# A change to a kernel

A Trainium2 kernel in Tile for eight cores. Each change is traced through the code before it is run; then its result is given, and at the end why.

## The inputs

From the reference program:

~~~python
kernel_name = 'mk_seq_postln_d1_jaxref_r8_bbdcb9'
~~~

The reference program's inputs, by name, type and shape, before any split over the cores:

~~~text
L0_attn_x: bfloat16 [1, 1024, 256]
L0_attn_wq: bfloat16 [2048, 256]
L0_attn_wk: bfloat16 [512, 256]
L0_attn_wv: bfloat16 [512, 256]
L0_attn_wo: bfloat16 [256, 2048]
L0_attn_q_gamma: bfloat16 [128]
L0_attn_k_gamma: bfloat16 [128]
L0_ffn_sw1: bfloat16 [2, 256, 176]
L0_ffn_sb1: bfloat16 [2, 176]
L0_ffn_sw2: bfloat16 [2, 176, 256]
L0_ffn_sb2: bfloat16 [2, 256]
L0_ffn_rw1: bfloat16 [32, 256, 176]
L0_ffn_rb1: bfloat16 [32, 176]
L0_ffn_rw2: bfloat16 [32, 176, 256]
L0_ffn_rb2: bfloat16 [32, 256]
L0_ffn_router_w: bfloat16 [256, 32]
L0_ffn_router_b: bfloat16 [32]
~~~

## The kernel

This version passes the check below.

~~~python
from contextlib import ExitStack
import concourse.bass as bass
import concourse.tile as tile
from concourse import mybir
BF = mybir.dt.bfloat16
F16 = mybir.dt.float16
F32 = mybir.dt.float32
ACT = mybir.ActivationFunctionType
ALU = mybir.AluOpType
AX = mybir.AxisListType
ENG = mybir.EngineType
T = 1024
D = 256
HD = 128
NB = 8
NE = 32
HID = 176
RT = 44
NT = 47
CAP = 50.0
EPS_QK = 1e-6
EPS_LN = 1e-5
GROUPS = [list(range(8))]
ORDER = [3, 7, 6, 5, 4, 2, 1, 0]
def input_shard_spec():
    r = ("core_a", "core_b", "hbm")
    kv = ("core_a", "core_b")
    return {
        "L0_attn_wq": (r, None),
        "L0_attn_wk": (kv, None),
        "L0_attn_wv": (kv, None),
        "L0_attn_wo": (None, r),
    }
def kernel(tc, ins, outs):
    nc = tc.nc
    x = ins["L0_attn_x"][0]
    wq, wk, wv, wo = (ins["L0_attn_" + n] for n in ("wq", "wk", "wv", "wo"))
    qg, kg = ins["L0_attn_q_gamma"], ins["L0_attn_k_gamma"]
    sw1, sb1, sw2, sb2 = (ins["L0_ffn_" + n] for n in ("sw1", "sb1", "sw2", "sb2"))
    rw1, rb1, rw2, rb2 = (ins["L0_ffn_" + n] for n in ("rw1", "rb1", "rw2", "rb2"))
    rtw, rtb = ins["L0_ffn_router_w"], ins["L0_ffn_router_b"]
    out = outs[0][0]
    mm = nc.tensor.matmul
    act = nc.scalar.activation
    V = nc.vector
    G = nc.gpsimd
    S = nc.sync
    with ExitStack() as top:
        cp = top.enter_context(tc.sbuf_pool(name="const", bufs=1))
        wp = top.enter_context(tc.sbuf_pool(name="work", bufs=2))
        sp = top.enter_context(tc.sbuf_pool(name="small", bufs=4))
        x_sb = cp.tile([128, NB, D], BF, name="x_sb")
        wqk_sb = cp.tile([128, 4, D], BF, name="wqk_sb")
        wo_sb = cp.tile([128, 2, D], BF, name="wo_sb")
        gam = cp.tile([128, 2], BF, name="gam")
        x_own = cp.tile([128, D], BF, name="x_own")
        xr = x.rearrange("(b p) d -> p b d", p=128)
        S.dma_start(out=x_sb[:, 0:2, :], in_=xr[:, 0:2, :])
        nc.scalar.dma_start(out=wqk_sb[:, 2, :], in_=wk[:, :])
        S.dma_start(out=x_sb[:, 2:4, :], in_=xr[:, 2:4, :])
        nc.scalar.dma_start(out=wqk_sb[:, 0:2, :], in_=wq.rearrange("(h p) d -> p h d", p=128))
        S.dma_start(out=x_sb[:, 4:6, :], in_=xr[:, 4:6, :])
        nc.scalar.dma_start(out=wqk_sb[:, 3, :], in_=wv[:, :])
        S.dma_start(out=x_sb[:, 6:8, :], in_=xr[:, 6:8, :])
        S.dma_start(out=gam[:, 0:1], in_=qg.rearrange("(p o) -> p o", o=1))
        S.dma_start(out=gam[:, 1:2], in_=kg.rearrange("(p o) -> p o", o=1))
        S.dma_start(out=wo_sb[:], in_=wo.rearrange("(c p) h -> p c h", p=128))
        pid = S.partition_id()
        S.dma_start(out=x_own[:], in_=x.rearrange("(p s) d -> s p d", s=8)[bass.ds(pid, 1), :, :].rearrange("o p d -> (o p) d"))
        b1m = cp.tile([128, 3, 128], BF, name="b1m")
        G.memset(b1m[:], 0.0)
        rbt = rb1.rearrange("e h -> (e h)").rearrange("(t p) -> t p", p=128)
        for r in range(4):
            for v in range(3):
                t0 = 16 * v + 4 * r
                if t0 < RT:
                    S.dma_start(out=b1m[32 * r:32 * r + 4, v, :], in_=rbt[t0:t0 + 4, :])
        sbf = sb1.rearrange("e h -> (e h)")
        S.dma_start(out=b1m[96:98, 2, :], in_=sbf[0:256].rearrange("(t p) -> t p", p=128))
        S.dma_start(out=b1m[98:99, 2, 0:96], in_=sbf[256:352].rearrange("(o p) -> o p", o=1))
        b2r = cp.tile([32, D], BF, name="b2r")
        S.dma_start(out=b2r[:], in_=rb2[:, :])
        b2s = cp.tile([2, D], BF, name="b2s")
        S.dma_start(out=b2s[:], in_=sb2[:, :])
        rw_b = cp.tile([128, 2, NE], BF, name="rw_b")
        S.dma_start(out=rw_b[:], in_=rtw.rearrange("(k p) e -> p k e", p=128))
        rb_b = cp.tile([1, NE], BF, name="rb_b")
        S.dma_start(out=rb_b[:], in_=rtb.rearrange("(o e) -> o e", o=1))
        w1 = cp.tile([128, 2, NE * HID], BF, name="w1")
        w1s = cp.tile([128, 2, 2 * HID], BF, name="w1s")
        w2 = cp.tile([128, NT, D], BF, name="w2")
        w1v = w1.rearrange("p k (e h) -> p k e h", h=HID)
        r1v = rw1.rearrange("e (k p) h -> p k e h", p=128)
        for k in range(2):
            S.dma_start(out=w1s[:, k, :].rearrange("p (e h) -> p e h", h=HID),
                        in_=sw1.rearrange("e (k p) h -> p k e h", p=128)[:, k, :, :])
        for e0 in range(0, NE, 16):
            for k in range(2):
                S.dma_start(out=w1v[:, k, e0:e0 + 16, :], in_=r1v[:, k, e0:e0 + 16, :])
        s2v = sw2.rearrange("e r d -> (e r) d")
        S.dma_start(out=w2[:, 44:46, :], in_=s2v[0:256, :].rearrange("(t p) d -> p t d", p=128))
        S.dma_start(out=w2[0:96, 46, :], in_=s2v[256:352, :])
        r2v = rw2.rearrange("e r d -> (e r) d").rearrange("(t p) d -> p t d", p=128)
        for t0 in range(0, RT, 11):
            S.dma_start(out=w2[:, t0:t0 + 11, :], in_=r2v[:, t0:t0 + 11, :])
        id_b = cp.tile([128, 128], BF, name="id_b")
        id_h = cp.tile([128, 128], F16, name="id_h")
        id_f = cp.tile([128, 128], F32, name="id_f")
        maskl = cp.tile([128, 128], BF, name="maskl")
        maskp = cp.tile([128, 128], F16, name="maskp")
        ones_b = cp.tile([128, 128], BF, name="ones_b")
        ind = cp.tile([128, 4, 128], BF, name="ind")
        sel = cp.tile([128, 3, 4, 128], BF, name="sel")
        sel_f = sel.rearrange("p v c q -> p v (c q)")
        rw_f = cp.tile([128, 2, NE], F32, name="rw_f")
        rb_f = cp.tile([1, NE], F32, name="rb_f")
        gg = cp.tile([128, 1], F32, name="gg")
        epsq = cp.tile([128, 1], F32, name="epsq")
        epsk = cp.tile([128, 1], F32, name="epsk")
        epsl = cp.tile([128, 1], F32, name="epsl")
        half2 = cp.tile([2, 128], BF, name="half2")
        ones_f = cp.tile([1, 128], F32, name="ones_f")
        warm = cp.tile([128, 512], BF, name="warm")
        xT = cp.tile([128, 2, T], BF, name="xT")
        wT = cp.tile([128, 2, 4, 128], BF, name="wT")
        woT = cp.tile([128, 2, D], BF, name="woT")
        qT = cp.tile([128, 2, T], BF, name="qT")
        kT = cp.tile([128, T], BF, name="kT")
        v_sb = cp.tile([128, NB, 128], BF, name="v_sb")
        cq = cp.tile([128, 2, NB], F32, name="cq")
        recv = cp.tile([128, 8, D], BF, name="recv")
        def affine(o, pattern, cmp, fill, base, cm):
            G.affine_select(out=o, in_=o, pattern=pattern, compare_op=cmp, fill=fill, base=base, channel_multiplier=cm)
        def sel_pieces():
            for r in range(4):
                yield ind[32 * r:32 * r + 4], [[1, 4], [0, 128]], ALU.is_equal, 0.0, 0, -1
            for r in range(4):
                o = sel_f[32 * r:32 * r + 32]
                yield o, [[2048, 3], [1, 512]], ALU.is_ge, 0.0, 512 * r, -HID
                yield o, [[-2048, 3], [-1, 512]], ALU.is_ge, 0.0, HID - 1 - 512 * r, HID
        with tc.collective(replica_groups=GROUPS, shared_outs=[recv[:]], sems=1) as cc, \
                tc.manual_schedule(engines={ENG.PE, ENG.Activation, ENG.DVE, ENG.Pool}), ExitStack() as work:
            V.memset(warm[:], 0.0)
            V.memset(id_b[:], 1.0)
            V.memset(epsq[:], EPS_QK * HD * CAP * CAP)
            V.memset(epsk[:], EPS_QK)
            V.memset(epsl[:], EPS_LN)
            V.memset(maskl[:], 0.0)
            V.memset(maskp[:], 0.0)
            V.memset(ones_b[:], 1.0)
            V.memset(id_h[:], 1.0)
            V.memset(id_f[:], 1.0)
            V.memset(half2[:], 0.5)
            V.memset(ones_f[:], 1.0)
            affine(id_b[:], [[-1, 128]], ALU.is_equal, 0.0, 0, 1)
            affine(id_h[:], [[-1, 128]], ALU.is_equal, 0.0, 0, 1)
            affine(maskl[:], [[-1, 128]], ALU.is_ge, -1e30, 0, 1)
            affine(maskp[:], [[-1, 128]], ALU.is_ge, -1000.0, 0, 1)
            affine(id_f[:], [[-1, 128]], ALU.is_equal, 0.0, 0, 1)
            G.memset(ind[:], 1.0)
            G.memset(sel[:], 1.0)
            pieces = sel_pieces()
            def acopy(o, i):
                act(o, i, ACT.Copy)
            nc.scalar.preload_act_table_set("natural_log_exp_and_others")
            pre = tc.psum_pool(name="pp", bufs=1)
            pp = pre.__enter__()
            def pbank(shape, dt):
                return pp.tile(shape, dt, name="b", bufs=6)
            wps = pp.tile([128, 512], F32, name="k", bufs=2)
            for _ in range(4):
                mm(wps[:], lhsT=warm[:, 0:128], rhs=warm[:], start=True, stop=True)
            sqk = cp.tile([128, T], BF, name="sqk")
            sqq = cp.tile([128, 2, T], BF, name="sqq")
            lnk = cp.tile([128, T], F32, name="lnk")
            rkb = cp.tile([128, T], F32, name="rkb")
            lnq = cp.tile([128, 2, NB], F32, name="lnq")
            def x_transpose(b0, copy):
                ps = pbank([128, 2, 256], BF)
                for k in range(2):
                    for j in range(2):
                        nc.tensor.transpose(ps[:, k, 128 * j:128 * j + 128], x_sb[:, b0 + j, 128 * k:128 * k + 128], id_b[:])
                copy(xT[:, :, 128 * b0:128 * b0 + 256], ps[:])
            def w_transpose(j0, n, copy):
                ps = pbank([128, 2, n, 128], BF)
                for k in range(2):
                    for j in range(n):
                        nc.tensor.transpose(ps[:, k, j, :], wqk_sb[:, j0 + j, 128 * k:128 * k + 128], id_b[:])
                copy(wT[:, :, j0:j0 + n, :], ps[:])
            def cs(c):
                return slice(512 * c, 512 * c + 512)
            def proj(c, j):
                ps = pp.tile([128, 512], F32, name="k", bufs=2) if j == 2 else pbank([128, 512], F32)
                for k in range(2):
                    mm(ps[:], lhsT=wT[:, k, j, :], rhs=xT[:, k, cs(c)], start=(k == 0), stop=(k == 1))
                return ps
            def k_sum(c):
                ps = pbank([128, 512], F32)
                mm(ps[:], lhsT=ones_b[:], rhs=sqk[:, cs(c)], start=True, stop=True)
                return ps
            def k_ln(c):
                act(lnk[:, cs(c)], ss_ps[c][:], ACT.Ln, bias=epsk[:], scale=1.0 / HD)
            def k_exp(c):
                act(rkb[:, cs(c)], lnk[:, cs(c)], ACT.Exp, scale=-0.5)
            def k_scale(c):
                V.scalar_tensor_tensor(kT[:, cs(c)], k_ps[c][:], gg[:], rkb[:, cs(c)], op0=ALU.mult, op1=ALU.mult)
            def q_square(c, h, eng):
                eng.tensor_tensor(sqq[:, h, cs(c)], qT[:, h, cs(c)], qT[:, h, cs(c)], op=ALU.mult)
            def q_ss(c, h):
                for j in range(4 * c, 4 * c + 4):
                    mm(ss_q[:, h, j:j + 1], lhsT=sqq[:, h, 128 * j:128 * j + 128], rhs=ones_b[:, 0:1], start=True, stop=True)
            k_ps, ss_ps = {}, {}
            x_transpose(0, V.tensor_copy)
            w_transpose(2, 1, V.tensor_copy)
            x_transpose(2, acopy)
            w_transpose(0, 2, V.tensor_copy)
            x_transpose(4, V.tensor_copy)
            x_transpose(6, V.tensor_copy)
            k_ps[0] = proj(0, 2)
            act(sqk[:, cs(0)], k_ps[0][:], ACT.Square)
            w_transpose(3, 1, V.tensor_copy)
            V.tensor_tensor(gg[:], gam[:, 0:1], gam[:, 1:2], op=ALU.mult)
            q00 = proj(0, 0)
            V.tensor_copy(qT[:, 0, cs(0)], q00[:])
            q_square(0, 0, G)
            k_ps[1] = proj(1, 2)
            act(sqk[:, cs(1)], k_ps[1][:], ACT.Square)
            q01 = proj(0, 1)
            V.tensor_copy(qT[:, 1, cs(0)], q01[:])
            q_square(0, 1, G)
            ss_ps[0] = k_sum(0)
            k_ln(0)
            q10 = proj(1, 0)
            acopy(qT[:, 0, cs(1)], q10[:])
            q11 = proj(1, 1)
            V.tensor_copy(qT[:, 1, cs(1)], q11[:])
            ss_ps[1] = k_sum(1)
            k_exp(0)
            k_ln(1)
            q_square(1, 0, V)
            q_square(1, 1, V)
            k_exp(1)
            k_scale(0)
            v_ps = [pbank([128, 4, 128], F32), pbank([128, 4, 128], F32)]
            def v_proj(c):
                for j in range(4 * c, 4 * c + 4):
                    for k in range(2):
                        mm(v_ps[c][:, j % 4, :], lhsT=xT[:, k, 128 * j:128 * j + 128], rhs=wT[:, k, 3, :], start=(k == 0), stop=(k == 1))
            ss_q = pbank([128, 2, NB], F32)
            v_proj(0)
            q_ss(0, 0)
            q_ss(0, 1)
            q_ss(1, 0)
            q_ss(1, 1)
            act(lnq[:], ss_q[:], ACT.Ln, bias=epsq[:], scale=CAP * CAP)
            act(cq[:], lnq[:], ACT.Exp, scale=-0.5)
            nc.scalar.preload_act_table(ACT.Tanh)
            k_scale(1)
            v_proj(1)
            for c in range(2):
                V.tensor_copy(v_sb[:, 4 * c:4 * c + 4, :], v_ps[c][:])
            ps = pbank([128, 2, 2, 128], BF)
            for h in range(2):
                for c in range(2):
                    nc.tensor.transpose(ps[:, h, c, :], wo_sb[:, c, 128 * h:128 * h + 128], id_b[:])
            V.tensor_copy(woT[:].rearrange("p h d -> p (h d)"), ps[:].rearrange("p h c d -> p (h c d)"))
            pre.__exit__(None, None, None)
            pa = work.enter_context(tc.psum_pool(name="pa", bufs=1))
            def bank(name, shape, dt):
                return pa.tile(shape, dt, name=name, bufs=2 if name == "tp" else 1)
            for _ in range(4):
                affine(*next(pieces))
            (rsem,) = cc.sems
            total = 0
            st = {}
            def scores(i, h):
                n = 128 * (i + 1)
                if h == 0:
                    st[i] = dict(t=wp.tile([128, 2, T], F16, name="t_", bufs=4))
                s = pa.tile([128, T], F32, name="s", bufs=2)
                for c0 in range(0, n, 512):
                    c1 = min(n, c0 + 512)
                    mm(s[:, c0:c1], lhsT=qT[:, h, 128 * i:128 * i + 128], rhs=kT[:, c0:c1], start=True, stop=True)
                mm(s[:, n - 128:n], lhsT=id_b[:], rhs=maskl[:], start=False, stop=True, skip_group_check=True)
                act(st[i]["t"][:, h, 0:n], s[:, 0:n], ACT.Tanh, scale=cq[:, h, i:i + 1])
            def rowmax(i):
                n = 128 * (i + 1)
                t_ = st[i]["t"]
                m = st[i]["m"] = sp.tile([128, 2], F32, name="m")
                src, w, f = t_, n, 0
                while w >= 256 and f < 3:
                    dst = wp.tile([128, 2, w // 2], F16, name="fold%d" % f)
                    V.tensor_tensor(dst[:], src[:, :, 0:w // 2], src[:, :, w // 2:w], op=ALU.max)
                    src, w, f = dst, w // 2, f + 1
                V.tensor_reduce(m[:], src[:, :, 0:w], axis=AX.X, op=ALU.max, negate=True)
            def shift(i):
                n = 128 * (i + 1)
                t_, m = st[i]["t"], st[i]["m"]
                V.tensor_scalar(t_[:, 0, 0:n], t_[:, 0, 0:n], m[:, 0:1], None, op0=ALU.add)
                if i >= 2:
                    G.tensor_scalar(t_[:, 1, 0:n], t_[:, 1, 0:n], 1.0, m[:, 1:2], op0=ALU.mult, op1=ALU.add)
                else:
                    V.tensor_scalar(t_[:, 1, 0:n], t_[:, 1, 0:n], m[:, 1:2], None, op0=ALU.add)
            def probs(i, h):
                d = st[i]
                if h == 0:
                    d["p"] = wp.tile([128, 2, NB, 128], BF, name="pT", bufs=3)
                for j0 in range(0, i + 1, 4):
                    j1 = min(i + 1, j0 + 4)
                    tp = bank("tp", [128, 4, 128], F32)
                    for j in range(j0, j1):
                        mm(tp[:, j - j0, :], lhsT=d["t"][:, h, 128 * j:128 * j + 128], rhs=id_h[:], start=True, stop=(j < i))
                        if j == i:
                            mm(tp[:, j - j0, :], lhsT=maskp[:], rhs=id_h[:], start=False, stop=True)
                    act(d["p"][:, h, j0:j1, :], tp[:, 0:j1 - j0, :], ACT.Exp, scale=CAP)
            def pv(i):
                d = st[i]
                d["o"] = bank("o", [128, 260], F32)
                for j in range(i + 1):
                    mm(d["o"][:, 0:256], lhsT=v_sb[:, j, :], rhs=d["p"][:, :, j, :], start=(j == 0), stop=(j == i))
                for h in range(2):
                    for j in range(i + 1):
                        mm(d["o"][:, 256 + h:257 + h], lhsT=d["p"][:, h, j, :], rhs=ones_b[:, 0:1], start=(j == 0), stop=(j == i))
            def out_t(i):
                d = st[i]
                d["oT"] = wp.tile([128, 2, 128], BF, name="oT")
                V.tensor_copy(d["oT"][:].rearrange("p h q -> p (h q)"), d["o"][:, 0:256])
                d["rs"] = sp.tile([128, 2], F32, name="rs")
                V.reciprocal(d["rs"][:], d["o"][:, 256:258])
            def out_p(i):
                d = st[i]
                pr = bank("misc", [128, 2, D], F32)
                for h in range(2):
                    mm(pr[:, h, :], lhsT=d["oT"][:, h, :], rhs=woT[:, h, :], start=True, stop=True)
                tmp = wp.tile([128, D], F32, name="tmp")
                V.tensor_scalar(tmp[:], pr[:, 0, :], d["rs"][:, 0:1], None, op0=ALU.mult)
                part = wp.tile([128, D], BF, name="part", bufs=8)
                V.scalar_tensor_tensor(part[:], pr[:, 1, :], d["rs"][:, 1:2], tmp[:], op0=ALU.mult, op1=ALU.add)
                return cc.remote_dma_broadcast_einops(recv[16 * i:16 * i + 16], part[:], remote_sem=rsem, rearrange="R (a S) c -> S a R c")
            def nth(k):
                return ORDER[k] if 0 <= k < NB else None
            for k in range(NB + 3):
                pt, pm, pe, po = nth(k), nth(k - 1), nth(k - 2), nth(k - 3)
                if pe is not None:
                    probs(pe, 0)
                if pt is not None:
                    scores(pt, 0)
                if po is not None:
                    pv(po)
                if pe is not None:
                    probs(pe, 1)
                if pt is not None:
                    scores(pt, 1)
                if pm is not None:
                    rowmax(pm)
                if po is not None:
                    out_t(po)
                if pm is not None:
                    shift(pm)
                if po is not None:
                    total += out_p(po)
                if k >= 1:
                    for pc in [p for _, p in zip(range(2), pieces)]:
                        affine(*pc)
            nc.scalar.preload_act_table_set("natural_log_exp_and_others")
            G.tensor_copy(rw_f[:], rw_b[:])
            G.tensor_copy(rb_f[:], rb_b[:])
            cc.wait_inc(rsem, total, acquire=[recv[:]])
        def layernorm(src_ps, dst):
            bs = sp.tile([128, 6], F32, name="bs")
            V.bn_stats(bs[:], src_ps)
            mv = sp.tile([128, 2], F32, name="mv")
            V.bn_aggr(mv[:], bs[:])
            lnv = sp.tile([128, 1], F32, name="lnv")
            act(lnv[:], mv[:, 1:2], ACT.Ln, bias=epsl[:])
            rstd = sp.tile([128, 1], F32, name="rstd")
            act(rstd[:], lnv[:], ACT.Exp, scale=-0.5)
            V.tensor_scalar(dst, src_ps, mv[:, 0:1], rstd[:], op0=ALU.subtract, op1=ALU.mult)
        with tc.psum_pool(name="pb", bufs=1) as pb, tc.manual_schedule(engines={ENG.PE, ENG.Activation, ENG.DVE}):
            def bank(shape, dt):
                return pb.tile(shape, dt, name="bank", bufs=7)
            acc = pb.tile([128, D], F32, name="y")
            mm(acc[:], lhsT=id_b[:], rhs=x_own[:], start=True, stop=False)
            for r in range(8):
                mm(acc[:], lhsT=id_b[:], rhs=recv[:, r, :], start=False, stop=(r == 7))
            x1 = cp.tile([128, D], F32, name="x1")
            layernorm(acc[:], x1[:])
            xt_ps = bank([128, 2, 128], F32)
            for k in range(2):
                nc.tensor.transpose(xt_ps[:, k, :], x1[:, 128 * k:128 * k + 128], id_f[:])
            xf = cp.tile([128, 2, 128], F32, name="xf")
            xb = cp.tile([128, 2, 128], BF, name="xb")
            act(xb[:], xt_ps[:], ACT.Copy)
            V.tensor_copy(xf[:], xt_ps[:])
            hr = cp.tile([128, 48, 128], BF, name="hr")
            hg = cp.tile([128, RT, 128], BF, name="hg")
            hps = {}
            def bias(us):
                for u in us:
                    v, r = divmod(u, 4)
                    hps[u] = bank([128, 4, 128], F32)
                    mm(hps[u][:], lhsT=b1m[32 * r:32 * r + 4, v, :], rhs=ind[32 * r:32 * r + 4], start=True, stop=False, skip_group_check=True)
            def up(u):
                nt = 4 if u < 11 else 3
                for c in range(nt):
                    t = 4 * u + c
                    if u < 11:
                        src, c0, mr = w1, 128 * t, 128
                    else:
                        src, c0 = w1s, 128 * c
                        mr = min(128, 2 * HID - c0)
                    for k in range(2):
                        mm(hps[u][0:mr, c, :], lhsT=src[:, k, c0:c0 + mr], rhs=xb[:, k, :], start=False, stop=(k == 1), skip_group_check=True)
                act(hr[:, 4 * u:4 * u + nt, :], hps[u][:, 0:nt, :], ACT.Relu, scale=1.0 if u < 11 else 0.5)
            gps = {}
            def gates(us):
                for u in us:
                    gps[u] = bank([128, 4, 128], F32)
                for c in range(4):
                    for u in us:
                        v, r = divmod(u, 4)
                        mm(gps[u][:, c, :], lhsT=sel[32 * r:32 * r + 32, v, c, :], rhs=gT[32 * r:32 * r + 32, :], start=True, stop=True)
            def gate_mul(u):
                V.tensor_tensor(hg[:, 4 * u:4 * u + 4, :], hr[:, 4 * u:4 * u + 4, :], gps[u][:], op=ALU.mult)
            def down(u, last=False):
                nt = 4 if u < 11 else 3
                for c in range(nt):
                    t = 4 * u + c
                    rows = 96 if t == 46 else 128
                    src = hg if u < 11 else hr
                    mm(y[:], lhsT=src[0:rows, t, :], rhs=w2[0:rows, t, :], start=False, stop=(last and c == nt - 1))
            lg = bank([128, NE], F32)
            mm(lg[:], lhsT=ones_f[:], rhs=rb_f[:], start=True, stop=False)
            for k in range(2):
                mm(lg[:], lhsT=xf[:, k, :], rhs=rw_f[:, k, :], start=False, stop=(k == 1))
            y = pb.tile([128, D], F32, name="y")
            bias([11, 0, 1, 2])
            mm(y[:], lhsT=half2[:], rhs=b2s[:], start=True, stop=False)
            up(11)
            mm(y[:], lhsT=id_f[:], rhs=x1[:], start=False, stop=False)
            v8 = sp.tile([128, 8], F32, name="v8")
            V.max(out=v8[:], in_=lg[:])
            ls = sp.tile([128, NE], F32, name="ls")
            V.tensor_scalar(ls[:], lg[:], v8[:, 0:1], None, op0=ALU.subtract)
            t6 = sp.tile([128, 1], F32, name="t6")
            V.tensor_tensor(t6[:], v8[:, 5:6], v8[:, 0:1], op=ALU.subtract)
            up(0)
            ex = sp.tile([128, NE], F32, name="ex")
            act(ex[:], ls[:], ACT.Exp)
            gw = sp.tile([128, NE], F32, name="gw")
            gs = sp.tile([128, 1], F32, name="gs")
            V.scalar_tensor_tensor(gw[:], ls[:], t6[:], ex[:], op0=ALU.is_ge, op1=ALU.mult, accum_out=gs[:])
            gr = sp.tile([128, 1], F32, name="gr")
            V.reciprocal(gr[:], gs[:])
            g4 = sp.tile([128, 4, NE], BF, name="g4")
            V.tensor_scalar(g4[:], gw[:].unsqueeze(1).to_broadcast([128, 4, NE]), gr[:], None, op0=ALU.mult)
            up(1)
            up(2)
            down(11)
            gt_ps = bank([128, 128], BF)
            nc.tensor.transpose(gt_ps[:], g4[:].rearrange("p a b -> p (a b)"), id_b[:])
            gT = cp.tile([128, 128], BF, name="gT")
            V.tensor_copy(gT[:], gt_ps[:])
            bias([3, 4, 5, 6])
            for u in (3, 4, 5, 6):
                up(u)
            gates([0, 1, 2])
            mm(y[:], lhsT=gT[0:32, :], rhs=b2r[:], start=False, stop=False)
            bias([7, 8, 9, 10])
            for u in (0, 1, 2):
                gate_mul(u)
            up(7)
            up(8)
            down(0)
            up(9)
            down(1)
            up(10)
            down(2)
            gates([3, 4, 5, 6])
            for u in (3, 4, 5, 6):
                gate_mul(u)
            down(3)
            down(4)
            gates([7, 8, 9, 10])
            for u in (7, 8, 9, 10):
                gate_mul(u)
            for u in (5, 6, 7, 8, 9):
                down(u)
            down(10, last=True)
            o_fin = cp.tile([128, D], BF, name="o_fin")
            layernorm(y[:], o_fin[:])
        allo = cp.tile([128, 8, D], BF, name="allo")
        with tc.collective(replica_groups=GROUPS, shared_outs=[allo[:]], sems=1) as cc:
            (rs2,) = cc.sems
            inc = cc.remote_dma_broadcast_einops(allo[:], o_fin[:], remote_sem=rs2, repeat="R p f -> S p R f")
            cc.wait_inc(rs2, inc, acquire=[allo[:]])
        S.dma_start(out=out.rearrange("(p s) d -> p s d", s=8), in_=allo[:])
~~~

## The check

Each version is built for the chip and then run in the instruction-level simulator with its race detector on. The run must end, and the outputs must be finite and agree with the reference within bounds. A version can fail by a data race, a semaphore race, a deadlock, NaN or inf, wrong values, a read of memory that it has not written, or a refusal by the build. The simulator fills memory that was never written with NaN and refuses most reads of bytes that still belong to an earlier tile. Tile gives a tile its slot at its first write; tiles of one tag take their slots in the order in which the code first writes them, while other ready work may be reordered; a deadlock over slots is found when the kernel is built.

## Change 1, to the kernel above

~~~diff
--- before.py
+++ after.py
@@ -67,25 +67,12 @@
         S.dma_start(out=wo_sb[:], in_=wo.rearrange("(c p) h -> p c h", p=128))
         pid = S.partition_id()
         S.dma_start(out=x_own[:], in_=x.rearrange("(p s) d -> s p d", s=8)[bass.ds(pid, 1), :, :].rearrange("o p d -> (o p) d"))
-        b1m = cp.tile([128, 3, 128], BF, name="b1m")
-        G.memset(b1m[:], 0.0)
-        rbt = rb1.rearrange("e h -> (e h)").rearrange("(t p) -> t p", p=128)
-        for r in range(4):
-            for v in range(3):
-                t0 = 16 * v + 4 * r
-                if t0 < RT:
-                    S.dma_start(out=b1m[32 * r:32 * r + 4, v, :], in_=rbt[t0:t0 + 4, :])
-        sbf = sb1.rearrange("e h -> (e h)")
-        S.dma_start(out=b1m[96:98, 2, :], in_=sbf[0:256].rearrange("(t p) -> t p", p=128))
-        S.dma_start(out=b1m[98:99, 2, 0:96], in_=sbf[256:352].rearrange("(o p) -> o p", o=1))
-        b2r = cp.tile([32, D], BF, name="b2r")
-        S.dma_start(out=b2r[:], in_=rb2[:, :])
+        rw_b = cp.tile([128, 2, NE], BF, name="rw_b")
+        rb_b = cp.tile([1, NE], BF, name="rb_b")
+        b1_b = cp.tile([128, 48], BF, name="b1_b")
+        b2x = cp.tile([128, D], BF, name="b2x")
         b2s = cp.tile([2, D], BF, name="b2s")
-        S.dma_start(out=b2s[:], in_=sb2[:, :])
-        rw_b = cp.tile([128, 2, NE], BF, name="rw_b")
-        S.dma_start(out=rw_b[:], in_=rtw.rearrange("(k p) e -> p k e", p=128))
-        rb_b = cp.tile([1, NE], BF, name="rb_b")
-        S.dma_start(out=rb_b[:], in_=rtb.rearrange("(o e) -> o e", o=1))
+        G.memset(b2x[:], 0.0)
         w1 = cp.tile([128, 2, NE * HID], BF, name="w1")
         w1s = cp.tile([128, 2, 2 * HID], BF, name="w1s")
         w2 = cp.tile([128, NT, D], BF, name="w2")
@@ -94,32 +81,34 @@
         for k in range(2):
             S.dma_start(out=w1s[:, k, :].rearrange("p (e h) -> p e h", h=HID),
                         in_=sw1.rearrange("e (k p) h -> p k e h", p=128)[:, k, :, :])
-        for e0 in range(0, NE, 16):
-            for k in range(2):
-                S.dma_start(out=w1v[:, k, e0:e0 + 16, :], in_=r1v[:, k, e0:e0 + 16, :])
+        for k in range(2):
+            S.dma_start(out=w1v[:, k, :, :], in_=r1v[:, k, :, :])
         s2v = sw2.rearrange("e r d -> (e r) d")
         S.dma_start(out=w2[:, 44:46, :], in_=s2v[0:256, :].rearrange("(t p) d -> p t d", p=128))
         S.dma_start(out=w2[0:96, 46, :], in_=s2v[256:352, :])
-        r2v = rw2.rearrange("e r d -> (e r) d").rearrange("(t p) d -> p t d", p=128)
-        for t0 in range(0, RT, 11):
-            S.dma_start(out=w2[:, t0:t0 + 11, :], in_=r2v[:, t0:t0 + 11, :])
+        S.dma_start(out=rw_b[:], in_=rtw.rearrange("(k p) e -> p k e", p=128))
+        S.dma_start(out=rb_b[:], in_=rtb.rearrange("(o e) -> o e", o=1))
+        r2v = rw2.rearrange("e r d -> (e r) d").rearrange("(p t) d -> p t d", t=RT)
+        for t0 in range(0, RT, 22):
+            S.dma_start(out=w2[:, t0:t0 + 22, :], in_=r2v[:, t0:t0 + 22, :])
+        S.dma_start(out=b1_b[:, 0:RT], in_=rb1.rearrange("e h -> (e h)").rearrange("(p t) -> p t", t=RT))
+        sbf = sb1.rearrange("e h -> (e h)")
+        S.dma_start(out=b1_b[:, 44:46], in_=sbf[0:256].rearrange("(t p) -> p t", p=128))
+        S.dma_start(out=b1_b[0:96, 46:47], in_=sbf[256:352].rearrange("(p o) -> p o", o=1))
+        S.dma_start(out=b2x.rearrange("(e r) d -> e r d", r=4)[:, 0, :], in_=rb2[:, :])
+        S.dma_start(out=b2s[:], in_=sb2[:, :])
         id_b = cp.tile([128, 128], BF, name="id_b")
         id_h = cp.tile([128, 128], F16, name="id_h")
-        id_f = cp.tile([128, 128], F32, name="id_f")
         maskl = cp.tile([128, 128], BF, name="maskl")
         maskp = cp.tile([128, 128], F16, name="maskp")
         ones_b = cp.tile([128, 128], BF, name="ones_b")
-        ind = cp.tile([128, 4, 128], BF, name="ind")
-        sel = cp.tile([128, 3, 4, 128], BF, name="sel")
-        sel_f = sel.rearrange("p v c q -> p v (c q)")
-        rw_f = cp.tile([128, 2, NE], F32, name="rw_f")
-        rb_f = cp.tile([1, NE], F32, name="rb_f")
+        zsel = cp.tile([128, 240], BF, name="zsel")
+        b1 = cp.tile([128, 48], F32, name="b1")
         gg = cp.tile([128, 1], F32, name="gg")
         epsq = cp.tile([128, 1], F32, name="epsq")
         epsk = cp.tile([128, 1], F32, name="epsk")
         epsl = cp.tile([128, 1], F32, name="epsl")
         half2 = cp.tile([2, 128], BF, name="half2")
-        ones_f = cp.tile([1, 128], F32, name="ones_f")
         warm = cp.tile([128, 512], BF, name="warm")
         xT = cp.tile([128, 2, T], BF, name="xT")
         wT = cp.tile([128, 2, 4, 128], BF, name="wT")
@@ -131,14 +120,7 @@
         recv = cp.tile([128, 8, D], BF, name="recv")
         def affine(o, pattern, cmp, fill, base, cm):
             G.affine_select(out=o, in_=o, pattern=pattern, compare_op=cmp, fill=fill, base=base, channel_multiplier=cm)
-        def sel_pieces():
-            for r in range(4):
-                yield ind[32 * r:32 * r + 4], [[1, 4], [0, 128]], ALU.is_equal, 0.0, 0, -1
-            for r in range(4):
-                o = sel_f[32 * r:32 * r + 32]
-                yield o, [[2048, 3], [1, 512]], ALU.is_ge, 0.0, 512 * r, -HID
-                yield o, [[-2048, 3], [-1, 512]], ALU.is_ge, 0.0, HID - 1 - 512 * r, HID
-        with tc.collective(replica_groups=GROUPS, shared_outs=[recv[:]], sems=1) as cc, \
+        with tc.collective(replica_groups=GROUPS, shared_outs=[recv[:]], sems=2) as cc, \
                 tc.manual_schedule(engines={ENG.PE, ENG.Activation, ENG.DVE, ENG.Pool}), ExitStack() as work:
             V.memset(warm[:], 0.0)
             V.memset(id_b[:], 1.0)
@@ -149,17 +131,12 @@
             V.memset(maskp[:], 0.0)
             V.memset(ones_b[:], 1.0)
             V.memset(id_h[:], 1.0)
-            V.memset(id_f[:], 1.0)
             V.memset(half2[:], 0.5)
-            V.memset(ones_f[:], 1.0)
             affine(id_b[:], [[-1, 128]], ALU.is_equal, 0.0, 0, 1)
             affine(id_h[:], [[-1, 128]], ALU.is_equal, 0.0, 0, 1)
             affine(maskl[:], [[-1, 128]], ALU.is_ge, -1e30, 0, 1)
             affine(maskp[:], [[-1, 128]], ALU.is_ge, -1000.0, 0, 1)
-            affine(id_f[:], [[-1, 128]], ALU.is_equal, 0.0, 0, 1)
-            G.memset(ind[:], 1.0)
-            G.memset(sel[:], 1.0)
-            pieces = sel_pieces()
+            G.memset(zsel[:], 0.0)
             def acopy(o, i):
                 act(o, i, ACT.Copy)
             nc.scalar.preload_act_table_set("natural_log_exp_and_others")
@@ -268,10 +245,8 @@
             pa = work.enter_context(tc.psum_pool(name="pa", bufs=1))
             def bank(name, shape, dt):
                 return pa.tile(shape, dt, name=name, bufs=2 if name == "tp" else 1)
-            for _ in range(4):
-                affine(*next(pieces))
-            (rsem,) = cc.sems
-            total = 0
+            V.tensor_reduce(zsel[:, 112:128], id_b[:].rearrange("p (r a) -> p a r", a=16), axis=AX.X, op=ALU.max)
+            total = {s_: 0 for s_ in cc.sems}
             st = {}
             def scores(i, h):
                 n = 128 * (i + 1)
@@ -327,7 +302,7 @@
                 V.tensor_copy(d["oT"][:].rearrange("p h q -> p (h q)"), d["o"][:, 0:256])
                 d["rs"] = sp.tile([128, 2], F32, name="rs")
                 V.reciprocal(d["rs"][:], d["o"][:, 256:258])
-            def out_p(i):
+            def out_p(i, sem):
                 d = st[i]
                 pr = bank("misc", [128, 2, D], F32)
                 for h in range(2):
@@ -336,7 +311,7 @@
                 V.tensor_scalar(tmp[:], pr[:, 0, :], d["rs"][:, 0:1], None, op0=ALU.mult)
                 part = wp.tile([128, D], BF, name="part", bufs=8)
                 V.scalar_tensor_tensor(part[:], pr[:, 1, :], d["rs"][:, 1:2], tmp[:], op0=ALU.mult, op1=ALU.add)
-                return cc.remote_dma_broadcast_einops(recv[16 * i:16 * i + 16], part[:], remote_sem=rsem, rearrange="R (a S) c -> S a R c")
+                return cc.remote_dma_broadcast_einops(recv[:, i, :], part[:], remote_sem=sem, rearrange="R (a S) c -> S (R a) c")
             def nth(k):
                 return ORDER[k] if 0 <= k < NB else None
             for k in range(NB + 3):
@@ -358,70 +333,67 @@
                 if pm is not None:
                     shift(pm)
                 if po is not None:
-                    total += out_p(po)
-                if k >= 1:
-                    for pc in [p for _, p in zip(range(2), pieces)]:
-                        affine(*pc)
+                    sem = cc.sems[1 if k == NB + 2 else 0]
+                    total[sem] += out_p(po, sem)
             nc.scalar.preload_act_table_set("natural_log_exp_and_others")
-            G.tensor_copy(rw_f[:], rw_b[:])
-            G.tensor_copy(rb_f[:], rb_b[:])
-            cc.wait_inc(rsem, total, acquire=[recv[:]])
-        def layernorm(src_ps, dst):
-            bs = sp.tile([128, 6], F32, name="bs")
-            V.bn_stats(bs[:], src_ps)
-            mv = sp.tile([128, 2], F32, name="mv")
-            V.bn_aggr(mv[:], bs[:])
-            lnv = sp.tile([128, 1], F32, name="lnv")
-            act(lnv[:], mv[:, 1:2], ACT.Ln, bias=epsl[:])
-            rstd = sp.tile([128, 1], F32, name="rstd")
-            act(rstd[:], lnv[:], ACT.Exp, scale=-0.5)
-            V.tensor_scalar(dst, src_ps, mv[:, 0:1], rstd[:], op0=ALU.subtract, op1=ALU.mult)
-        with tc.psum_pool(name="pb", bufs=1) as pb, tc.manual_schedule(engines={ENG.PE, ENG.Activation, ENG.DVE}):
-            def bank(shape, dt):
-                return pb.tile(shape, dt, name="bank", bufs=7)
-            acc = pb.tile([128, D], F32, name="y")
+            G.tensor_copy(b1[:, 0:RT], b1_b[:, 0:RT])
+            G.tensor_scalar(b1[:, RT:NT], b1_b[:, RT:NT], 0.5, 0.0, op0=ALU.mult, op1=ALU.add)
+            work.close()
+            pb = work.enter_context(tc.psum_pool(name="pb", bufs=1))
+            def bank(shape, dt, name="up", bufs=5):
+                return pb.tile(shape, dt, name=name, bufs=bufs)
+            acc = pb.tile([128, D], F32, name="y", bufs=1)
             mm(acc[:], lhsT=id_b[:], rhs=x_own[:], start=True, stop=False)
-            for r in range(8):
-                mm(acc[:], lhsT=id_b[:], rhs=recv[:, r, :], start=False, stop=(r == 7))
+            for g, blocks in enumerate((ORDER[:-1], ORDER[-1:])):
+                sem = cc.sems[g]
+                cc.wait_inc(sem, total[sem], acquire=[recv[:, i, :] for i in blocks])
+                for i in blocks:
+                    mm(acc[:], lhsT=zsel[:, 112 - 16 * i:240 - 16 * i], rhs=recv[:, i, :], start=False, stop=(i == ORDER[-1]))
+            def ln_stats(src_ps):
+                bs = sp.tile([128, 6], F32, name="bs")
+                V.bn_stats(bs[:], src_ps)
+                mv = sp.tile([128, 2], F32, name="mv")
+                V.bn_aggr(mv[:], bs[:])
+                lnv = sp.tile([128, 1], F32, name="lnv")
+                act(lnv[:], mv[:, 1:2], ACT.Ln, bias=epsl[:])
+                rstd = sp.tile([128, 1], F32, name="rstd")
+                act(rstd[:], lnv[:], ACT.Exp, scale=-0.5)
+                return mv[:, 0:1], rstd[:]
+            def ln_apply(dst, src_ps, stats):
+                V.tensor_scalar(dst, src_ps, stats[0], stats[1], op0=ALU.subtract, op1=ALU.mult)
             x1 = cp.tile([128, D], F32, name="x1")
-            layernorm(acc[:], x1[:])
-            xt_ps = bank([128, 2, 128], F32)
-            for k in range(2):
-                nc.tensor.transpose(xt_ps[:, k, :], x1[:, 128 * k:128 * k + 128], id_f[:])
-            xf = cp.tile([128, 2, 128], F32, name="xf")
-            xb = cp.tile([128, 2, 128], BF, name="xb")
-            act(xb[:], xt_ps[:], ACT.Copy)
-            V.tensor_copy(xf[:], xt_ps[:])
+            xhl = cp.tile([128, 2, D], BF, name="xhl")
+            xt = cp.tile([128, 2, 2, 128], BF, name="xt")
+            stats = ln_stats(acc[:])
+            ln_apply(xhl[:, 0, :], acc[:], stats)
+            ln_apply(x1[:], acc[:], stats)
+            V.tensor_tensor(xhl[:, 1, :], x1[:], xhl[:, 0, :], op=ALU.subtract)
+            def x1_transpose(v):
+                ps = bank([128, 2, 128], BF, "rt", 2)
+                for k in range(2):
+                    nc.tensor.transpose(ps[:, k, :], xhl[:, v, 128 * k:128 * k + 128], id_b[:])
+                act(xt[:, v], ps[:], ACT.Copy)
             hr = cp.tile([128, 48, 128], BF, name="hr")
             hg = cp.tile([128, RT, 128], BF, name="hg")
-            hps = {}
-            def bias(us):
-                for u in us:
-                    v, r = divmod(u, 4)
-                    hps[u] = bank([128, 4, 128], F32)
-                    mm(hps[u][:], lhsT=b1m[32 * r:32 * r + 4, v, :], rhs=ind[32 * r:32 * r + 4], start=True, stop=False, skip_group_check=True)
-            def up(u):
+            w1t = w1.rearrange("p k (m t) -> p k t m", t=RT)
+            def up(u, eng):
                 nt = 4 if u < 11 else 3
+                ps = bank([128, 4, 128], F32)
                 for c in range(nt):
                     t = 4 * u + c
-                    if u < 11:
-                        src, c0, mr = w1, 128 * t, 128
+                    mr = 96 if t == 46 else 128
+                    for k in range(2):
+                        lhsT = w1t[:, k, t, :] if u < 11 else w1s[:, k, 128 * c:128 * c + mr]
+                        mm(ps[0:mr, c, :], lhsT=lhsT, rhs=xt[:, 0, k, :], start=(k == 0), stop=(k == 1))
+                for c in range(nt):
+                    t = 4 * u + c
+                    mr = 96 if t == 46 else 128
+                    if eng is V:
+                        V.tensor_scalar(hr[0:mr, t, :], ps[0:mr, c, :], b1[0:mr, t:t + 1], 0.0, op0=ALU.add, op1=ALU.max)
                     else:
-                        src, c0 = w1s, 128 * c
-                        mr = min(128, 2 * HID - c0)
-                    for k in range(2):
-                        mm(hps[u][0:mr, c, :], lhsT=src[:, k, c0:c0 + mr], rhs=xb[:, k, :], start=False, stop=(k == 1), skip_group_check=True)
-                act(hr[:, 4 * u:4 * u + nt, :], hps[u][:, 0:nt, :], ACT.Relu, scale=1.0 if u < 11 else 0.5)
-            gps = {}
-            def gates(us):
-                for u in us:
-                    gps[u] = bank([128, 4, 128], F32)
-                for c in range(4):
-                    for u in us:
-                        v, r = divmod(u, 4)
-                        mm(gps[u][:, c, :], lhsT=sel[32 * r:32 * r + 32, v, c, :], rhs=gT[32 * r:32 * r + 32, :], start=True, stop=True)
+                        act(hr[0:mr, t, :], ps[0:mr, c, :], ACT.Relu, bias=b1[0:mr, t:t + 1], scale=1.0 if u < 11 else 0.5)
             def gate_mul(u):
-                V.tensor_tensor(hg[:, 4 * u:4 * u + 4, :], hr[:, 4 * u:4 * u + 4, :], gps[u][:], op=ALU.mult)
+                V.tensor_tensor(hg[:, 4 * u:4 * u + 4, :], hr[:, 4 * u:4 * u + 4, :], gT[:].unsqueeze(1).to_broadcast([128, 4, 128]), op=ALU.mult)
             def down(u, last=False):
                 nt = 4 if u < 11 else 3
                 for c in range(nt):
@@ -429,66 +401,66 @@
                     rows = 96 if t == 46 else 128
                     src = hg if u < 11 else hr
                     mm(y[:], lhsT=src[0:rows, t, :], rhs=w2[0:rows, t, :], start=False, stop=(last and c == nt - 1))
-            lg = bank([128, NE], F32)
-            mm(lg[:], lhsT=ones_f[:], rhs=rb_f[:], start=True, stop=False)
-            for k in range(2):
-                mm(lg[:], lhsT=xf[:, k, :], rhs=rw_f[:, k, :], start=False, stop=(k == 1))
-            y = pb.tile([128, D], F32, name="y")
-            bias([11, 0, 1, 2])
-            mm(y[:], lhsT=half2[:], rhs=b2s[:], start=True, stop=False)
-            up(11)
-            mm(y[:], lhsT=id_f[:], rhs=x1[:], start=False, stop=False)
+            x1_transpose(0)
+            up(11, None)
+            up(0, V)
+            x1_transpose(1)
+            up(1, None)
+            lg = bank([128, NE], F32, "rt", 2)
+            for v in range(2):
+                for k in range(2):
+                    mm(lg[:], lhsT=xt[:, v, k, :], rhs=rw_b[:, k, :], start=(v == 0 and k == 0), stop=False)
+            mm(lg[:], lhsT=ones_b[0:1, :], rhs=rb_b[:], start=False, stop=True)
             v8 = sp.tile([128, 8], F32, name="v8")
             V.max(out=v8[:], in_=lg[:])
             ls = sp.tile([128, NE], F32, name="ls")
             V.tensor_scalar(ls[:], lg[:], v8[:, 0:1], None, op0=ALU.subtract)
             t6 = sp.tile([128, 1], F32, name="t6")
             V.tensor_tensor(t6[:], v8[:, 5:6], v8[:, 0:1], op=ALU.subtract)
-            up(0)
             ex = sp.tile([128, NE], F32, name="ex")
             act(ex[:], ls[:], ACT.Exp)
+            up(2, None)
             gw = sp.tile([128, NE], F32, name="gw")
             gs = sp.tile([128, 1], F32, name="gs")
             V.scalar_tensor_tensor(gw[:], ls[:], t6[:], ex[:], op0=ALU.is_ge, op1=ALU.mult, accum_out=gs[:])
             gr = sp.tile([128, 1], F32, name="gr")
             V.reciprocal(gr[:], gs[:])
-            g4 = sp.tile([128, 4, NE], BF, name="g4")
-            V.tensor_scalar(g4[:], gw[:].unsqueeze(1).to_broadcast([128, 4, NE]), gr[:], None, op0=ALU.mult)
-            up(1)
-            up(2)
+            g4 = sp.tile([128, NE, 4], BF, name="g4")
+            V.tensor_scalar(g4[:], gw[:].unsqueeze(2).to_broadcast([128, NE, 4]), gr[:], None, op0=ALU.mult)
+            up(3, V)
+            y = pb.tile([128, D], F32, name="y", bufs=1)
+            for v in range(2):
+                mm(y[:], lhsT=id_b[:], rhs=xhl[:, v, :], start=(v == 0), stop=False)
             down(11)
-            gt_ps = bank([128, 128], BF)
-            nc.tensor.transpose(gt_ps[:], g4[:].rearrange("p a b -> p (a b)"), id_b[:])
+            up(4, None)
+            gt_ps = bank([128, 128], BF, "rt", 2)
+            nc.tensor.transpose(gt_ps[:], g4[:].rearrange("p e r -> p (e r)"), id_b[:])
             gT = cp.tile([128, 128], BF, name="gT")
-            V.tensor_copy(gT[:], gt_ps[:])
-            bias([3, 4, 5, 6])
-            for u in (3, 4, 5, 6):
-                up(u)
-            gates([0, 1, 2])
-            mm(y[:], lhsT=gT[0:32, :], rhs=b2r[:], start=False, stop=False)
-            bias([7, 8, 9, 10])
-            for u in (0, 1, 2):
+            act(gT[:], gt_ps[:], ACT.Copy)
+            up(5, V)
+            up(6, None)
+            mm(y[:], lhsT=gT[:], rhs=b2x[:], start=False, stop=False)
+            for u in (0, 1, 2, 3):
                 gate_mul(u)
-            up(7)
-            up(8)
+            up(7, V)
             down(0)
-            up(9)
             down(1)
-            up(10)
+            up(8, None)
             down(2)
-            gates([3, 4, 5, 6])
-            for u in (3, 4, 5, 6):
+            down(3)
+            for u in (4, 5, 6):
                 gate_mul(u)
-            down(3)
+            up(9, V)
             down(4)
-            gates([7, 8, 9, 10])
+            up(10, None)
             for u in (7, 8, 9, 10):
                 gate_mul(u)
+            mm(y[:], lhsT=half2[:], rhs=b2s[:], start=False, stop=False)
             for u in (5, 6, 7, 8, 9):
                 down(u)
             down(10, last=True)
             o_fin = cp.tile([128, D], BF, name="o_fin")
-            layernorm(y[:], o_fin[:])
+            ln_apply(o_fin[:], y[:], ln_stats(y[:]))
         allo = cp.tile([128, 8, D], BF, name="allo")
         with tc.collective(replica_groups=GROUPS, shared_outs=[allo[:]], sems=1) as cc:
             (rs2,) = cc.sems
~~~

### Trace

1. The diff, in order.
- The bias loads change: `b1m`, `b2r` and their memset go. `b1_b` [128,48] and `b2x` [128,256] come, and only `b2x` gets a `G.memset`.
- Weight loads: `w1` in two DMAs. `w2` and the routed biases use `(p t)` with t=44 instead of `(t p)`.
- Constants: `id_f`, `ind`, `sel`, `rw_f`, `rb_f`, `ones_f` go; `zsel` [128,240] and `b1` [128,48] F32 come.
- The first collective has `sems=2`; `total` becomes a dictionary.
- `out_p` sends to `recv[:, i, :]` with `S (R a) c`.
- `work.close()` drops pool `pa`; `pb` opens inside the collective with tags `up` (5), `rt` (2) and `y` (1).
- The sum over `recv` uses windows of `zsel`; LayerNorm is split; x1 becomes a bf16 pair `xhl`.
- `up` applies its bias from `b1` on ScalarE or VectorE; gates come from one `gT`; the issue order of the FFN changes.

2. Is the new exchange layout summed properly? Sender R puts rows 8a+S of `part` at partition 16R+a, column block i, of core S. The reduce `id_b[:].rearrange("p (r a) -> p a r", a=16)` gives `zsel[p,112+a]` = 1 when p mod 16 = a. For i=3 the window is columns 64 to 191, so the ones fall at output columns 48 to 63, which is 16i+a. For i=7 the window is 0:128, for i=0 it is 112:240; both lie inside 240. Output row 16i+a therefore sums eight ranks for token 128i+8a+S, which is row p=16i+a of `x_own`. This agrees with the `(p s)` view.

3. Do the two semaphores count properly? `sem = cc.sems[1 if k == NB + 2 else 0]`: po starts at k=3 with block 3 and ends at k=10 with `ORDER[7]` = 0. Seven broadcasts add to semaphore 0 and one to semaphore 1. The loop waits for `total` of each, and acquires blocks `ORDER[:-1]`, then `ORDER[-1:]`. No increment for block 0 can fill the first wait. The split closes.

4. Accumulation in `acc`: `start=True` on `x_own`, then eight matmuls, `stop` at i=0, the last. `acc` has its own tag `y` with one buffer, so a whole bank. The later `y` uses the same slot; its first write comes after `ln_apply(x1[:], acc[:], stats)` in program order, and that read releases `acc`. No cycle.

5. PSUM space: `up` 5 + `rt` 2 + `y` 1 = 8 banks. `[128,4,128]` F32 is 2048 bytes, exactly one bank. `pa` is closed before `pb` opens. Slot order in `up` is 11, 0, 1, 2, 3, 4, ...: `up(4)` takes the fifth other slot after reuse begins with u=11 as first tenant. Counting: 11, 0, 1, 2, 3 fill five; `up(4)` takes the slot of 11, whose Relus precede in program order. `rt` holds transpose 0, transpose 1, `lg`, `gt_ps`; `lg` needs the ScalarE copy of transpose 0, which is issued earlier. Every awaited release is earlier on its engine, so no deadlock shows.

6. Zero regions in `up`: each c runs k=0 with `start=True`, k=1 with `stop=True`, before the next c starts. The Trainium skill's PSUM page says a `first_mm` clears bits and not data, so closed groups in the same bank keep their sums. The reading Relus all come after the matmuls of that tile.

7. Index algebra of the FFN. `w1t[:, k, t, :]` takes hidden rows 44m+t. `w2` partition p, tile t holds row 44p+t, and `b1_b[:, 0:RT]` the same. The expert of row 44p+t is p // 4, since 4·44 = 176. `g4` as [NE,4] gives `gT` row 4e+r = gate e. `b2x` is zero save rows 4e, so `gT` times `b2x` adds each `rb2` row once. The memset of `b2x` precedes its DMA. The shared tiles get 0.5 through `scale` and the halved `b1`, and `up(11, None)` is on ScalarE. The algebra holds.

8. Operand legality: `G.tensor_scalar` and `G.tensor_copy` work on SBUF only. `gate_mul` reads SBUF twice, both from partition 0. The transposes write BF from BF. The reduce into bf16 is a max. `b1[0:mr, t:t+1]` is an F32 pointer scalar. The load of `sbf[0:256]` as `p t` has a strided last dimension; the DMA page calls that one descriptor per element, 256 here, far under the limit.

9. Who writes every byte of `b1_b`? The writers are:
`b1_b[:, 0:RT]`: columns 0 to 43, all partitions.
`b1_b[:, 44:46]`: columns 44 and 45, all partitions.
`b1_b[0:96, 46:47]`: column 46, partitions 0 to 95 only.
Nothing writes column 46 on partitions 96 to 127, and no memset covers `b1_b`; the only new memset in that hunk is `G.memset(b2x[:], 0.0)`.

10. Who reads those bytes? `G.tensor_copy(b1[:, 0:RT], b1_b[:, 0:RT])` stays inside what was written. `G.tensor_scalar(b1[:, RT:NT], b1_b[:, RT:NT], 0.5, 0.0, ...)` reads columns 44, 45 and 46 on all 128 partitions. It therefore reads 32 elements, `b1_b[96:128, 46]`, that were never written. They hold the simulator's NaN, and 0.5·NaN + 0 writes NaN into `b1[96:128, 46]`.

11. Does a later restriction excuse it? `up(11)` uses `b1[0:mr, t:t+1]` with mr = 96 for t = 46, and `down(11)` uses 96 rows of `hr` and `w2`. So those NaNs reach no output. The read itself still happens on Pool, before the FFN, on every schedule. `w2[96:128, 46]` and `hr[96:128, 46]` are also unwritten, but their readers stop at row 96; only this instruction does not.

12. Remaining places: `xhl`, `xt`, `gT` are fully written before use. `b1_b` columns 47 are neither written nor read. `recv` is wholly filled by eight blocks of 128 partitions.

13. Weighing: layout, semaphores, banks and slot order close. The one certain fault is the Pool read of 32 unwritten elements of `b1_b`, met on every schedule. It is best described as a read of memory never written; since the memory is filled with NaN it could instead be named as a NaN on the way. A pass remains possible only if just the outputs are examined. The forecast is a failure at `G.tensor_scalar(b1[:, RT:NT], ...)`.

Verdict before the run: it reads memory that it has not written, or goes out of bounds (chance of passing: 20 in 100).

### Result

The version read memory that it had not written, or went out of bounds.

~~~text
concourse.bass_interp.WorkerFailure: Worker process crashed during simulation: 1 (exit code 1), 2 (exit code 1), 4 (exit code 1), 5 (exit code 1), 6 (exit code 1), 7 (exit code 1), 8 (exit code 1)
Worker 1 raised RuntimeError: Attempt to read data for sbuf tensor b1_b_123 (id: 13) accessed memory that's partially uninitialized
(The other workers' errors are in this exception's `raised`, and on stderr.)
~~~

## Trying a fix

Steps 9 and 10 found it. The tensor `b1_b_123` in the message is `b1_b`; its "partially uninitialized" read is the Pool `tensor_scalar` over `b1_b[:, RT:NT]`. The 32 unwritten elements need a defined value before the loads, as `b2x` already gets. No other printed tile needs it.

~~~diff
--- before.py
+++ after.py
@@ -74,4 +74,5 @@
         b2s = cp.tile([2, D], BF, name="b2s")
         G.memset(b2x[:], 0.0)
+        G.memset(b1_b[:], 0.0)
         w1 = cp.tile([128, 2, NE * HID], BF, name="w1")
         w1s = cp.tile([128, 2, 2 * HID], BF, name="w1s")
~~~

The memset covers all 48 columns and precedes the three loads, which overwrite their own bytes in dependency order. Column 46 on partitions 96 to 127 stays 0, so `b1` gets 0 there and its readers stop at row 96. No tile, slot, semaphore or count is added. The remaining risk is a fault behind the first one, in the new exchange, the split LayerNorm or the bf16 pair, though steps 2 to 8 hold. Chance of passing: 86 in 100.

The patched version passed the check.

The run bears out the unwritten read as the fault and shows no second one; the patched version was not run on a chip. The memset cures the fault, which is one of the check's rule; by the code it changes no output on a chip. It gives up a little freedom: the three loads of `b1_b` now wait for a Pool memset. The Pool cast could instead be split, with column 46 read on 96 partitions. The forecast's "steps 2 to 8 hold" is too wide: their conclusions do, but steps 3 and 5 each contain a false sentence.

## Why change 1 failed

A read like that of this `tensor_scalar` must find every byte of its operand written, whether or not a later instruction uses the result. The rule comes from the check, which the message applies to the source tile of the cast. Before the change the bias tile was cleared whole by `G.memset(b1m[:], 0.0)`, so its partial loads left no gap.

By the code a chip would be unharmed by these bytes: they reach only `b1[96:128, 46]`, and `up(11)` stops at `mr` = 96, `down(11)` at `rows` = 96. No chip run is shown.

The trace in hindsight. Steps 9 and 10 decided it: the list of three writers against a read of 128 partitions. One claim in step 10 is false: that the read "writes NaN into `b1[96:128, 46]`". The simulator refused the read, so no such write is shown. Step 3 says "The loop waits for `total` of each"; `cc.wait_inc` executes nothing by default, and this core's later reads and writes of the acquired `recv` blocks wait. Its counts, seven broadcasts and one, are right. Step 5 first says that `up(4)` takes "the fifth other slot after reuse begins", which is false; its count just after is right: `up(4)` is the first to reuse a slot, that of 11.

The open doubt of step 13, NaN or unwritten read, is settled by the message. The trace named no second fault; the patched version keeps the exchange, bank and slot order that it closed, and passes.

To carry over. When a tile is filled by several partial writes, list the rows and columns each one writes, and compare them with the full extent of every instruction that reads the tile, including a cast whose extra rows nobody uses.
